# A change to a kernel

A Trainium2 kernel in raw Bass. Each change is traced through the code before it is run; then its result is given, and at the end why.

## The inputs

From the reference program:

~~~python
kernel_name = 'mk_xattn_seq_d2_seqx_r8_9f6288'
~~~

The reference program's inputs, by name, type and shape:

~~~text
x: float32 [8, 128, 256]
ctx_2048: float32 [8, 128, 256]
mask_Bx1xSxS2_ff0: float32 [8, 1, 128, 128]
mask_BxS2_ik0: int32 [8, 128]
L0_xattn_Wq: float32 [256, 256]
L0_xattn_bq: float32 [256]
L0_xattn_Wk: float32 [256, 64]
L0_xattn_bk: float32 [64]
L0_xattn_Wv: float32 [256, 64]
L0_xattn_bv: float32 [64]
L0_xattn_Wo: float32 [256, 256]
L0_xattn_bo: float32 [256]
L0_xattn_gamma: float32 [256]
L0_xattn_beta: float32 [256]
L1_xattn_q_w: float32 [256, 256]
L1_xattn_q_b: float32 [256]
L1_xattn_kv_w: float32 [256, 512]
L1_xattn_kv_b: float32 [512]
L1_xattn_out_w: float32 [256, 256]
L1_xattn_out_b: float32 [256]
L1_xattn_postnorm_w: float32 [256]
L1_xattn_mlp_w1: float32 [256, 1024]
L1_xattn_mlp_b1: float32 [1024]
L1_xattn_mlp_w2: float32 [1024, 256]
L1_xattn_mlp_b2: float32 [256]
~~~

## The kernel

This version passes the check below. Parts that the changes do not touch are left out, as marked.

~~~python
from contextlib import ExitStack
import concourse.bass as bass
from concourse import mybir
F32 = mybir.dt.float32
BF16 = mybir.dt.bfloat16
I32 = mybir.dt.int32
ALU = mybir.AluOpType
ACT = mybir.ActivationFunctionType
AX = mybir.AxisListType
NB, S, H = 8, 128, 256
T = NB * S
HC = H // 128
NH0, KV0, D0 = 32, 8, 8
G0 = NH0 // KV0
# ... lines 15 to 20 stand in the diff
BANKS = 8
LOWEST = -3.0e38
MASKED = -1.0e30
UNITS = 2 * NB
# ... lines 25 to 34 stand in the diff
            return ctx.enter_context(nc.sbuf_tensor(name, shape, dt))
        def bank(name):
# ... lines 37 to 46 stand in the diff
        probs = sb("probs", [128, 2, BANKS * 512])
        x_cols = probs[:, 1, 0:HC * T].rearrange("p (c t) -> p c t", c=HC)
        c_cols = probs[:, 1, HC * T:2 * HC * T].rearrange("p (c t) -> p c t", c=HC)
        wq0_sb, wo0_sb = sb("wq0_sb", [128, HC, H]), sb("wo0_sb", [128, HC, H])
        wk0_sb = sb("wk0_sb", [128, HC, KV0 * D0])
# ... lines 52 to 71 stand in the diff
        v1_ones = sb("v1_ones", [128, 2, 2, NH1, 32])
        mask_all = sb("mask_all", [128, NB, S])
        mask_rows = sb("mask_rows", [128, 2, S])
        mask_sb = sb("mask_sb", [128, 2, S])
        resid0 = sb("resid0", [128, NB, H])
# ... lines 77 to 84 left out
        y, y_scaled = sb("y", [128, H]), sb("y_scaled", [128, H])
        stats, mean_var = sb("stats", [128, 6]), sb("mean_var", [128, 2])
        mean_sq, spread, inv_std = sb("mean_sq", [128, 1]), sb("spread", [128, 1]), sb("inv_std", [128, 1])
        normed = sb("normed", [128, 2, H])
# ... lines 89 to 91 left out
        normed_cols = sb("normed_cols", [128, HC, T])
        result = sb("result", [128, 2, H])
        s1_bank = [bank("s1_bank0"), bank("s1_bank1")]
# ... lines 95 to 111 stand in the diff
        ld_mask, ld_resid, mask_ready, mask_rows_ready = (sem(n) for n in (
            "ld_mask", "ld_resid", "mask_ready", "mask_rows_ready"))
        resid0_ready = sem("resid0_ready")
        s1_ready, max_ready, neg_ready, neg_rest_ready, neg_mid_ready, max_split, maxT_ready, max_cols_sb = (sem(n) for n in (
            "s1_ready", "max_ready", "neg_ready", "neg_rest_ready", "neg_mid_ready", "max_split", "maxT_ready", "max_cols_sb"))
        max_rows = sem("max_rows")
        s2_ready, p_ready, pv_ready, o_sb, oT_ready, inv_ready, attn_ready = (sem(n) for n in (
            "s2_ready", "p_ready", "pv_ready", "o_sb", "oT_ready", "inv_ready", "attn_ready"))
        attnT_ready, attnT_sb, wo_ready, y_ready, moments, spread_ready, std_ready = (sem(n) for n in (
            "attnT_ready", "attnT_sb", "wo_ready", "y_ready", "moments", "spread_ready", "std_ready"))
        bn_done, scaled_ready, normed_ready, resid12_ready = (sem(n) for n in (
            "bn_done", "scaled_ready", "normed_ready", "resid12_ready"))
        xT_ready, xT_sb = sem("xT_ready"), sem("xT_sb")
        h_mm, h_ready, mlp_mm, result_ready = sem("h_mm"), sem("h_ready"), sem("mlp_mm"), sem("result_ready")
        stored = [sem("stored0"), sem("stored1")]
        passed, stacks_ones = sem("passed"), sem("stacks_ones")
        rows_one, rows_set, query_row_set = sem("rows_one"), sem("rows_set"), sem("query_row_set")
# ... lines 129 to 143 left out
        def need(eng, semaphore, count):
            if not isinstance(count, int) or count > 0:
# ... lines 146 to 151 stand in the diff
            if layer == 0:
                n = (u - par) * (16 * 6 // 2) + 16 * 6
            else:
                n = (u - par - NB) * (16 * 7 // 2) + (16 * 6 * NB // 2 + 16 * 7)
            need(eng, stack_ld[par][half], n)
# ... lines 157 to 217 stand in the diff
                    n8 = 8 * S
                    k_halves = k_stack[:, par, :].rearrange("r (c x) -> r c x", c=2)
                    for first, part, n in PAIRS:
# ... lines 221 to 227 stand in the diff
                    sp.dma_start(k_stack[MASK_ROW:MASK_ROW + 1, par, cols],
                                 key_bias_dram[at(b), :].rearrange("o (a s) -> o a s", a=1).broadcast_to([1, 8, S])).then_inc(stack_ld[par][half], 16)
            for j in range(3):
                store_job(j)
            sp.wait_ge(stacks_init, 1)
# ... lines 233 to 259 stand in the diff
                if i_is(i, -1):
                    sp.wait_ge(key_bias_ready, 1)
                    sp.dma_start(key_bias_dram, key_bias[:, :]).then_inc(key_bias_stored, 16)
# ... lines 263 to 270 stand in the diff
                sp.wait_ge(result_ready, b + 1)
                sp.dma_start(out[b], result[:, b % 2, :]).then_inc(stored[b % 2], 16)
            for par in range(2):
                sp.wait_ge(stored[par], 16 * NB // 2)
        @block.gpsimd
        def _(pool):
            pool.sem_inc(resid12_ready, 3)
            pool.memset(ident[:, :], 0.0).then_inc(zeroed, 1)
            pool.wait_ge(zeroed, 1)
            pool.affine_select(out=ident[:, :], in_=ident[:, :], compare_op=ALU.not_equal, fill=1.0,
# ... lines 281 to 296 stand in the diff
                    need(pool, max_ready, (i + 1) * BANKS)
                    alone(pool)
                    pool.tensor_copy(mask_rows[:, par, :], mask_all[:, at(i + 2), :].rearrange("q o s -> q (o s)")).then_inc(mask_rows_ready, 1)
                if l1 == 0:
                    need(pool, s2_ready, i * BANKS)
                    alone(pool)
# ... lines 303 to 311 stand in the diff
                    if l2 == 0:
                        pool.wait_ge(vctx_sb, NB)
                        pool.tensor_copy(v0_ones[:, par, :, 0:D0],
                                         v_ctx[:, at(i), 0:KV0 * D0].rearrange("p o (k d) -> p (o k) d", d=D0)).then_inc(v_ready, 1)
                    else:
                        pool.tensor_copy(v1_ones[:, par, 0, :, 0:D1],
                                         v_ctx[:, at(i - NB), KV0 * D0:].rearrange("p o (k d) -> p (o k) d", d=D1))
                        pool.wait_ge(vlat_sb, i - NB + 1)
# ... lines 320 to 337 stand in the diff
                    if lpv == 0:
                        pool.tensor_scalar(spread[:, :], mean_var[:, 1:2], EPS, None, ALU.add).then_inc(spread_ready, 1)
# ... lines 340 to 345 left out
        def _(pe):
            def project(out_ap, w, cols, m, n):
                for c in range(HC):
# ... lines 349 to 365 stand in the diff
                                   start=(c == 0), stop=(c == HC - 1))
                mm.then_inc(vctx_mm, 1)
# ... lines 368 to 384 left out
            def maxima_turned(u, layer, lpr):
# ... lines 386 to 396 left out
                pe.matmul(m0_bank[0:3 * heads, 0:S], neg_parts[:, 0:3 * heads], ident_bf[:, :], start=True, stop=True).then_inc(maxT_ready, 1)
            def pass2(u, par, layer, k):
# ... lines 399 to 406 stand in the diff
                    if k == 0:
# ... lines 408 to 419 left out
                mm.then_inc(s2_ready, 1)
            def values(u, par, layer, half):
# ... lines 422 to 427 stand in the diff
                        kv = 4 * half + j
                        mm = pe.matmul(pv_bank[32 * j:32 * j + 32, :], v0_ones[:, par, kv, :], probs[:, par, kv * 512:(kv + 1) * 512],
# ... lines 430 to 478 left out
            def latent_keys(b):
                for m in range(HC):
                    mm = project(m0_bank[:, m * S:(m + 1) * S], wk1_sb, lambda c: latent_cols[:, c, :], m, 128)
                mm.then_inc(job_mm, 1)
            def latent_values(b):
                pe.wait_ge(job_staged, b * 2 + JOBS0 + 1)
# ... lines 485 to 493 stand in the diff
                for k in range(BANKS):
                    if l2 is not None:
# ... lines 496 to 498 left out
                    if k == 3 and lpr == 0:
# ... lines 500 to 508 stand in the diff
                        if k in (0, 2):
                            values(i - 1, 1 - par, lpv, k // 2)
# ... lines 511 to 520 left out
                    if k == 6 and lpv is not None:
# ... lines 522 to 578 stand in the diff
                last.then_inc(job_staged, 1)
# ... lines 580 to 598 left out
            def result_out(u, layer):
                act.wait_ge(xT_ready, u + 3)
                src = m0_bank[:, 0:H].rearrange("p (m t) -> p m t", m=HC)
                if layer == 0:
                    need(act, vlat_mm, u + 1)
# ... lines 604 to 616 stand in the diff
                act.activation(k_stack[96:128, par, n0:n1], some.broadcast_to([32, n1 - n0]), ACT.Identity,
                               scale=0.0, bias=1.0).then_inc(rows_one, 1)
# ... lines 619 to 621 left out
            def step(i, par, lay):
                l1, l2, lpv, lpr, lld = lay
                if i_is(i, 0) or i_is(i, 1):
                    constant_rows(par)
# ... lines 626 to 633 stand in the diff
                        values_out(i - 1, lpv, k // 2)
# ... lines 635 to 638 left out
                    if k == (7 if i_is(i, -1) else 5) and l1 is not None:
# ... lines 640 to 687 stand in the diff
                    need(dve, max_split, u)
# ... lines 689 to 736 left out
            def split_maxima(u, layer):
# ... lines 738 to 748 left out
                dve.tensor_tensor(part[2], rest_of_max, part[1], ALU.subtract).then_inc(max_split, 1)
            def norm(u, par, layer):
                dve.wait_ge(std_ready, u + 1)
# ... lines 752 to 770 stand in the diff
                        maxima(i + 1, 1 - par, l1, 2 * k)
# ... lines 772 to 787 left out
                if i_is(i, -1):
                    dve.wait_ge(ld_keym, 16)
                    dve.tensor_scalar(key_bias[:, :], key_mask_sb[:, :], 0.0, MASKED, ALU.is_equal, ALU.mult).then_inc(key_bias_ready, 1)
            iterate(dve, step)
            for b in range(NB):
# ... lines 793 to 806 stand in the diff
    from concourse.bass_utils import run_bass_kernel_spmd
    a = {k: np.asarray(v) for k, v in inputs.items()}
    def cols(w):
        return np.ascontiguousarray(w.reshape(-1, 128, w.shape[1]).transpose(1, 0, 2))
    def tokens(v):
        return cols(v.reshape(T, H).T)
    def d_major(w, heads, d):
        return w.reshape(-1, heads, d).transpose(0, 2, 1).reshape(-1, heads * d)
    kv_w = a["L1_xattn_kv_w"].reshape(H, NH1, D1, 2)
# ... lines 816 to 836 stand in the diff
    for name, v in arrays.items():
# ... lines 838 to 844 left out
~~~

## The check

Each version is built for the chip and then run in the instruction-level simulator with its race detector on. The run must end, and the outputs must be finite and agree with the reference within bounds. A version can fail by a data race, a semaphore race, a deadlock, NaN or inf, wrong values, a read of memory that it has not written, or a refusal by the build. The simulator fills memory that was never written with NaN and refuses most reads of bytes that still belong to an earlier tile.

## Change 1, to the kernel above

~~~diff
--- before.py
+++ after.py
@@ -15,6 +15,8 @@
 NH1, D1 = 16, 16
 F = 4 * H
 FC = F // 128
+BIAS_VALUES = HC + 1 + HC + HC + FC
+ROW_VALUES = KV0 * D0 + H + 6 * H
 SCALE0 = float(D0) ** -0.5
 SCALE1 = 1.0 / D1
 EPS = 1e-6
@@ -25,10 +27,14 @@
 MASK_ROW, MAX_ROW, ROWS = 96, 97, 100
 HALF_COL1 = (8 * S, 0)
 PAIRS = ((0, 0, 3), (3, 1, 2), (5, 2, 1))
-STORED0 = 3 * 16 + 2 * 48
-JOBS0 = 10
-def cross_attention_layers(nc, xT, x, cT, mask, key_mask, wq0, bq0, wk0, bk0, wv0, bv0, wo0, bo0, gamma, beta,
-                           wq1, bq1, wk1, bk1, wv1, bv1, wo1, bo1, post_w, w1, b1, w2, b2, out):
+JOB = [(kind, m, b, n) for b, n in ((0, 1), (1, 3), (4, 4)) for kind, m in (("q0", 0), ("q0", 1), ("k0", 0))]
+JOB += [("k1", m, b, 4) for b in (0, 4) for m in range(2)]
+JOBS0 = len(JOB)
+JOBS_L0 = 9
+JOB_BUFS = 3
+HIDDEN_AT = {(16, 0): (0,), (16, 2): (1,), (16, 3): (2,), (16, 6): (3,), (16, 7): (4,), (17, 0): (5, 6), (17, 7): (7,)}
+STORED0 = [16 * len(range(n, JOBS0, JOB_BUFS)) for n in range(JOB_BUFS)]
+def cross_attention_layers(nc, xT, x, cT, mask, key_mask, biases, rows, wq0, wk0, wv, wo0, wq1, wk1, wo1, w1, w2, out):
     ctx = ExitStack()
     with ctx:
         def sb(name, shape, dt=F32):
@@ -37,10 +43,10 @@
             return ctx.enter_context(nc.psum_tensor(name, [128, 512], F32))
         def sem(name):
             return ctx.enter_context(nc.semaphore(name))
-        q0_parts = nc.dram_tensor("q0_parts", [2, 3, NB // 2, H, S], BF16, kind="Internal").ap()
-        k0_parts = nc.dram_tensor("k0_parts", [2, 3, NB // 2, KV0 * D0, S], BF16, kind="Internal").ap()
+        q0_parts = nc.dram_tensor("q0_parts", [NB, 3, H, S], BF16, kind="Internal").ap()
+        k0_parts = nc.dram_tensor("k0_parts", [NB, 3, KV0 * D0, S], BF16, kind="Internal").ap()
         q1_parts = nc.dram_tensor("q1_parts", [NB, 3, H, S], BF16, kind="Internal").ap()
-        k1_parts = nc.dram_tensor("k1_parts", [NB, 2, 3, H, S], BF16, kind="Internal").ap()
+        k1_parts = nc.dram_tensor("k1_parts", [2, NB, 3, H, S], BF16, kind="Internal").ap()
         key_bias_dram = nc.dram_tensor("key_bias_dram", [NB, S], BF16, kind="Internal").ap()
         q_stack = sb("q_stack", [128, 2, NH0 * S], BF16)
         k_stack = sb("k_stack", [128, 2, 2 * NH1 * S], BF16)
@@ -52,20 +58,19 @@
         wv_sb = sb("wv_sb", [128, HC, KV0 * D0 + H])
         wq1_sb, wk1_sb, wo1_sb = (sb(n, [128, HC, H]) for n in ("wq1_sb", "wk1_sb", "wo1_sb"))
         w1_sb, w2_sb = sb("w1_sb", [128, HC, F]), sb("w2_sb", [128, FC, H])
-        bq0_sb, bq1_sb, bk1_sb = (sb(n, [128, HC]) for n in ("bq0_sb", "bq1_sb", "bk1_sb"))
-        bk0_sb, b1_sb = sb("bk0_sb", [KV0 * D0, 1]), sb("b1_sb", [128, FC])
-        bv_row = sb("bv_row", [128, KV0 * D0 + H])
-        bo0_row, gamma_row, beta_row, bo1_row, post_row, b2_row = (
-            sb(n, [128, H]) for n in ("bo0_row", "gamma_row", "beta_row", "bo1_row", "post_row", "b2_row"))
+        biases_sb = sb("biases_sb", [128, BIAS_VALUES])
+        bq0_sb, bk0_sb, bq1_sb, bk1_sb, b1_sb = pieces(biases_sb, (HC, 1, HC, HC, FC))
+        rows_sb = sb("rows_sb", [128, ROW_VALUES])
+        bv_row, bo0_row, gamma_row, beta_row, bo1_row, post_row, b2_row = pieces(rows_sb, (KV0 * D0 + H,) + 6 * (H,))
         ident = sb("ident", [128, 128])
         minus_half = sb("minus_half", [128, 1])
         key_mask_sb = sb("key_mask_sb", [NB, S], I32)
         key_bias = sb("key_bias", [NB, S], BF16)
-        staged = sb("staged", [128, 2, 512])
-        rest = sb("rest", [128, 2, 512])
-        part_store = sb("part_store", [128, 2, 3 * 512], BF16)
-        parts = part_store[:, :, :].rearrange("c n (p x) -> c n p x", p=3)
-        parts_lat = part_store[:, :, 0:3 * H].rearrange("c n (p x) -> c n p x", p=3)
+        staged = sb("staged", [128, JOB_BUFS, 512])
+        rest = sb("rest", [128, JOB_BUFS, 512])
+        part_store = sb("part_store", [128, JOB_BUFS, 4 * 3 * S], BF16)
+        staged_lat, rest_lat = staged[:, 1:3, 0:H], rest[:, 1:3, 0:H]
+        parts_lat = part_store[:, 1:3, 0:3 * H].rearrange("c n (p x) -> c n p x", p=3)
         v_ctx = sb("v_ctx", [128, NB, KV0 * D0 + H])
         v_lat = sb("v_lat", [128, NB, H])
         v0_ones = sb("v0_ones", [128, 2, KV0, 32])
@@ -95,17 +100,18 @@
         s2_bank = [bank("s2_bank0"), bank("s2_bank1")]
         pv_bank, ot_bank = bank("pv_bank"), bank("ot_bank")
         m0_bank, m1_bank = bank("m0_bank"), bank("m1_bank")
-        job_bank = [s2_bank[0], s2_bank[1], pv_bank, ot_bank]
+        h_bank, o_bank = s1_bank + s2_bank, [m0_bank, m1_bank, pv_bank, ot_bank]
+        job_bank = [ot_bank, s2_bank[0], s2_bank[1], pv_bank]
         ld_wq0, ld_wk0, ld_wk1, ld_wv = (sem(n) for n in ("ld_wq0", "ld_wk0", "ld_wk1", "ld_wv"))
-        ld_x = [sem("ld_x0"), sem("ld_x1")]
-        ld_c = [sem("ld_c0"), sem("ld_c1")]
+        ld_x = {0: sem("ld_x0"), 1: sem("ld_x1"), 4: sem("ld_x4")}
+        ld_c = {0: sem("ld_c0"), 1: sem("ld_c1"), 4: sem("ld_c4")}
         ld_bias, ld_rows, ld_wo0, ld_w1l, ld_mlp, ld_keym = (sem(n) for n in (
             "ld_bias", "ld_rows", "ld_wo0", "ld_w1l", "ld_mlp", "ld_keym"))
         consts, bias_scaled, stacks_init, zeroed = sem("consts"), sem("bias_scaled"), sem("stacks_init"), sem("zeroed")
         key_bias_ready, key_bias_stored = sem("key_bias_ready"), sem("key_bias_stored")
         job_mm, job_staged, job_rest, job_mid, job_split = (sem(n) for n in (
             "job_mm", "job_staged", "job_rest", "job_mid", "job_split"))
-        job_stored = [sem("job_stored0"), sem("job_stored1")]
+        job_stored = [sem(f"job_stored{n}") for n in range(JOB_BUFS)]
         vctx_mm, vctx_sb, vlat_mm, vlat_sb, v_ready = (sem(n) for n in (
             "vctx_mm", "vctx_sb", "vlat_mm", "vlat_sb", "v_ready"))
         stack_ld = [[sem(f"stack_ld{par}{half}") for half in range(2)] for par in range(2)]
@@ -146,6 +152,12 @@
                 eng.wait_ge(semaphore, count)
         def alone(eng):
             eng.sem_inc(passed, 1)
+        def job_views(j):
+            kind, m, b, n = JOB[j]
+            rows = KV0 * D0 if kind == "k0" else 128
+            whole = [t[0:rows, j % JOB_BUFS, 0:n * S].rearrange("c (b t) -> c b t", b=n) for t in (staged, rest)]
+            part = part_store[0:rows, j % JOB_BUFS, 0:n * 3 * S].rearrange("c (b p t) -> c b p t", b=n, p=3)
+            return whole[0], whole[1], [part[:, :, p, :] for p in range(3)]
         def at(u, size=1):
             return bass.ds(u, size)
         def stack_need(eng, u, par, layer, half):
@@ -157,61 +169,53 @@
         block = ctx.enter_context(nc.Block())
         @block.sync
         def _(sp):
-            sp.dma_start(wq0_sb[:, :, :], wq0).then_inc(ld_wq0, 16)
-            for half in range(2):
-                sp.dma_start(x_cols[:, :, half * 512:(half + 1) * 512], xT[:, :, half * 512:(half + 1) * 512]).then_inc(ld_x[half], 16)
-                if half == 0:
-                    sp.dma_start(bq0_sb[:, :], bq0).then_inc(ld_bias, 16)
-                    sp.dma_start(bk0_sb[:, :], bk0).then_inc(ld_bias, 16)
-                    sp.dma_start(bq1_sb[:, :], bq1).then_inc(ld_bias, 16)
-                    sp.dma_start(bk1_sb[:, :], bk1).then_inc(ld_bias, 16)
-                    sp.dma_start(wk0_sb[:, :, :], wk0).then_inc(ld_wk0, 16)
-                sp.dma_start(c_cols[:, :, half * 512:(half + 1) * 512], cT[:, :, half * 512:(half + 1) * 512]).then_inc(ld_c[half], 16)
-            sp.dma_start(wk1_sb[:, :, :], wk1).then_inc(ld_wk1, 16)
-            sp.dma_start(wv_sb[:, :, 0:KV0 * D0], wv0).then_inc(ld_wv, 16)
-            sp.dma_start(wv_sb[:, :, KV0 * D0:], wv1).then_inc(ld_wv, 16)
+            def load_columns(b, n):
+                cols = slice(b * S, (b + n) * S)
+                sp.dma_start(x_cols[:, :, cols], xT[:, :, cols]).then_inc(ld_x[b], 16)
+                if b == 0:
+                    sp.dma_start(wq0_sb[:, :, :], wq0).then_inc(ld_wq0, 16)
+                sp.dma_start(c_cols[:, :, cols], cT[:, :, cols]).then_inc(ld_c[b], 16)
+            sp.dma_start(biases_sb[:, :], biases).then_inc(ld_bias, 16)
+            load_columns(0, 1)
+            sp.dma_start(wk0_sb[:, :, :], wk0).then_inc(ld_wk0, 16)
+            load_columns(1, 3)
+            load_columns(4, 4)
             def store_job(j):
-                kind, m, half = JOB[j]
+                kind, m, b, n = JOB[j]
                 rows = KV0 * D0 if kind == "k0" else 128
+                dst = {"q0": q0_parts, "k0": k0_parts, "k1": k1_parts[0]}[kind]
                 sp.wait_ge(job_split, j + 1)
-                src = parts[0:rows, j % 2, :, :]
-                if kind == "k1":
-                    for p in range(3):
-                        sp.dma_start(k1_parts[4 * half:4 * half + 4, 0, p, m * 128:(m + 1) * 128, :].rearrange("b c t -> c b t"),
-                                     src[:, p, :].rearrange("c (b t) -> c b t", b=4)).then_inc(job_stored[j % 2], 16)
-                else:
-                    dst = k0_parts[half, :, :, :, :] if kind == "k0" else q0_parts[half, :, :, m * 128:(m + 1) * 128, :]
-                    sp.dma_start(dst.rearrange("p b c t -> c (p b) t"),
-                                 src.rearrange("c p (b t) -> c (p b) t", b=4)).then_inc(job_stored[j % 2], 16)
+                sp.dma_start(dst[b:b + n, :, m * 128:m * 128 + rows, :].rearrange("b p c t -> c (b p) t"),
+                             part_store[0:rows, j % JOB_BUFS, 0:n * 3 * S].rearrange("c (x t) -> c x t", t=S)).then_inc(job_stored[j % JOB_BUFS], 16)
             def store_latents(b):
                 for n in range(2):
-                    dst = q1_parts[at(b), :, :, :] if n == 0 else k1_parts[at(b), 1, :, :, :]
+                    dst = q1_parts[at(b), :, :, :] if n == 0 else k1_parts[1, at(b), :, :, :]
                     sp.wait_ge(job_split, b * 2 + (JOBS0 + 1 + n))
                     alone(sp)
                     sp.dma_start(dst.rearrange("o p (m c) t -> c (o p m) t", c=128),
-                                 parts_lat[:, n, :, :].rearrange("c p (m t) -> c (p m) t", m=HC)).then_inc(job_stored[n], 16)
+                                 parts_lat[:, n, :, :].rearrange("c p (m t) -> c (p m) t", m=HC)).then_inc(job_stored[n + 1], 16)
             def load_stack(v, par, layer, half):
                 need(sp, s2_ready, (v - 2) * BANKS + 4 * (half + 1))
                 alone(sp)
                 if layer == 0:
-                    early = isinstance(v, int) and v < 4
-                    sp.wait_ge(job_stored[0], 16 * (2 if early else 3))
-                    sp.wait_ge(job_stored[1], 16 * (1 if early else 3))
+                    done = (1 if v == 0 else 2 if v < 4 else 3) if isinstance(v, int) else 3
+                    for n in range(JOB_BUFS):
+                        sp.wait_ge(job_stored[n], 16 * done)
                     alone(sp)
                     qn, kn = 16 * S, 4 * S
-                    which = 0 if early else 1
                     for first, part, n in PAIRS:
-                        src = q0_parts[which, part:part + 1, at(v - 4 * which), :, :].rearrange("o c (d h) t -> (o c) d (h t)", d=D0)
+                        src = q0_parts[at(v), part:part + 1, :, :].rearrange("o c (d h) t -> (o c) d (h t)", d=D0)
                         sp.dma_start(q_stack[first * D0:(first + n) * D0, par, half * qn:(half + 1) * qn],
                                      src[:, :, half * qn:(half + 1) * qn].broadcast_to([n, D0, qn])).then_inc(stack_ld[par][half], 16)
-                        src = k0_parts[which, 0:n, at(v - 4 * which), :, :].rearrange("c o (d h) t -> (o c) d (h t)", d=D0)
+                        src = k0_parts[at(v), 0:n, :, :].rearrange("o c (d h) t -> (o c) d (h t)", d=D0)
                         sp.dma_start(k_stack[first * D0:(first + n) * D0, par, half * kn:(half + 1) * kn],
                                      src[:, :, half * kn:(half + 1) * kn]).then_inc(stack_ld[par][half], 16)
                 else:
                     b = v - NB
                     sp.wait_ge(rows_set, 2)
-                    sp.wait_ge(job_stored[0], b * 16 + (STORED0 + 16))
-                    sp.wait_ge(job_stored[1], b * 16 + (STORED0 + 16))
+                    sp.wait_ge(job_stored[0], STORED0[0])
+                    sp.wait_ge(job_stored[1], b * 16 + (STORED0[1] + 16))
+                    sp.wait_ge(job_stored[2], b * 16 + (STORED0[2] + 16))
                     alone(sp)
                     first_col = HALF_COL1[half]
                     cols = slice(first_col, first_col + 8 * S)
@@ -221,7 +225,7 @@
                         src = q1_parts[at(b), part:part + 1, :, :].rearrange("o c (d h) t -> (o c) d (h t)", d=D1)
                         sp.dma_start(q_stack[first * D1:(first + n) * D1, par, cols],
                                      src[:, :, half * n8:(half + 1) * n8].broadcast_to([n, D1, n8])).then_inc(stack_ld[par][half], 16)
-                        src = k1_parts[at(b), :, 0:n, :, :].rearrange("o a c (d h) t -> (o c) d a (h t)", d=D1)
+                        src = k1_parts[:, at(b), 0:n, :, :].rearrange("a o c (d h) t -> (o c) d a (h t)", d=D1)
                         sp.dma_start(k_halves[first * D1:(first + n) * D1, :, cols],
                                      src[:, :, :, half * n8:(half + 1) * n8]).then_inc(stack_ld[par][half], 16)
                     sp.wait_ge(key_bias_stored, 16)
@@ -233,27 +237,28 @@
             load_stack(0, 0, 0, 0)
             sp.dma_start(mask_all[:, :, :], mask.rearrange("b q s -> q b s")).then_inc(ld_mask, 16)
             load_stack(0, 0, 0, 1)
+            sp.dma_start(wv_sb[:, :, :], wv).then_inc(ld_wv, 16)
+            sp.dma_start(wk1_sb[:, :, :], wk1).then_inc(ld_wk1, 16)
+            sp.dma_start(rows_sb[:, :], rows.broadcast_to([128, ROW_VALUES])).then_inc(ld_rows, 16)
             for j in range(3, 6):
                 store_job(j)
+            sp.wait_ge(stacks_init, 2)
+            for half in range(2):
+                load_stack(1, 1, 0, half)
+            for j in range(6, JOBS_L0):
+                store_job(j)
             sp.dma_start(key_mask_sb[:, :], key_mask).then_inc(ld_keym, 16)
-            sp.dma_start(wo0_sb[:, :, :], wo0).then_inc(ld_wo0, 16)
-            sp.dma_start(bv_row[:, 0:KV0 * D0], bv0.broadcast_to([128, KV0 * D0])).then_inc(ld_rows, 16)
-            sp.dma_start(bv_row[:, KV0 * D0:], bv1.broadcast_to([128, H])).then_inc(ld_rows, 16)
-            for row, src in ((bo0_row, bo0), (gamma_row, gamma), (beta_row, beta), (bo1_row, bo1), (post_row, post_w), (b2_row, b2)):
-                sp.dma_start(row[:, :], src.broadcast_to([128, H])).then_inc(ld_rows, 16)
             sp.dma_start(resid0[:, :, :], x.rearrange("b q c -> q b c")).then_inc(ld_resid, 16)
-            for j in range(6, JOBS0):
-                store_job(j)
             def step(i, par, lay):
                 l1, l2, lpv, lpr, lld = lay
-                if lld is not None:
+                if lld is not None and not i_is(i, -1):
                     load_stack(i + 2, par, lld, 0)
                 if l1 is not None:
                     sp.wait_ge(max_cols_sb, i + 2)
                     heads = NH1 if l1 else NH0
                     sp.dma_start(q_stack[MAX_ROW:MAX_ROW + 3, 1 - par, 0:heads * S],
                                  max_cols[0:3 * heads, :]).then_inc(max_rows, 16)
-                if lld is not None:
+                if lld is not None and not i_is(i, -1):
                     load_stack(i + 2, par, lld, 1)
                 if lpr == 0:
                     store_latents(i - 2)
@@ -263,8 +268,10 @@
                     sp.dma_start(wq1_sb[:, :, :], wq1).then_inc(ld_w1l, 16)
                     sp.dma_start(wo1_sb[:, :, :], wo1).then_inc(ld_w1l, 16)
                 if i_is(i, 0):
+                    sp.dma_start(wo0_sb[:, :, :], wo0).then_inc(ld_wo0, 16)
+                    for j in range(JOBS_L0, JOBS0):
+                        store_job(j)
                     sp.dma_start(w1_sb[:, :, :], w1).then_inc(ld_mlp, 16)
-                    sp.dma_start(b1_sb[:, :], b1).then_inc(ld_mlp, 16)
                     sp.dma_start(w2_sb[:, :, :], w2).then_inc(ld_mlp, 16)
             iterate(sp, step)
             for b in range(NB):
@@ -281,16 +288,25 @@
                                base=0, pattern=[[-1, 128]], channel_multiplier=1).then_inc(consts, 1)
             pool.wait_ge(consts, 1)
             pool.tensor_copy(ident_bf[:, :], ident[:, :]).then_inc(consts, 1)
-            pool.wait_ge(ld_bias, 64)
-            pool.tensor_scalar(bq0_sb[:, :], bq0_sb[:, :], SCALE0, None, ALU.mult).then_inc(bias_scaled, 1)
-            pool.tensor_scalar(bq1_sb[:, :], bq1_sb[:, :], SCALE1, None, ALU.mult).then_inc(bias_scaled, 1)
+            pool.wait_ge(ld_bias, 16)
+            pool.tensor_scalar(bq0_sb, bq0_sb, SCALE0, None, ALU.mult).then_inc(bias_scaled, 1)
+            pool.tensor_scalar(bq1_sb, bq1_sb, SCALE1, None, ALU.mult).then_inc(bias_scaled, 1)
             pool.memset(minus_half[:, :], -0.5).then_inc(consts, 1)
             pool.memset(v0_ones[:, :, :, :], 1.0).then_inc(consts, 1)
             pool.memset(v1_ones[:, :, :, :, :], 1.0).then_inc(consts, 1)
+            def split(j):
+                staged_b, rest_b, part = job_views(j)
+                pool.wait_ge(job_staged, j + 1)
+                pool.wait_ge(job_split, j)
+                pool.tensor_tensor(rest_b, staged_b, part[0], ALU.subtract).then_inc(job_rest, 1)
+                pool.wait_ge(job_rest, j + 1)
+                pool.tensor_copy(part[1], rest_b).then_inc(job_mid, 1)
+                pool.wait_ge(job_mid, j + 1)
+                pool.tensor_tensor(part[2], rest_b, part[1], ALU.subtract).then_inc(job_split, 1)
             pool.wait_ge(ld_mask, 16)
             pool.tensor_copy(mask_rows[:, 0, :], mask_all[:, 0, :]).then_inc(mask_rows_ready, 1)
             pool.wait_ge(consts, 5)
-            pool.wait_ge(ld_rows, 128)
+            pool.wait_ge(ld_rows, 16)
             def step(i, par, lay):
                 l1, l2, lpv, lpr, lld = lay
                 if lld == 0:
@@ -303,9 +319,11 @@
                     pool.wait_ge(ld_mask, 16)
                     pool.tensor_copy(mask_sb[:, 1 - par, :], mask_all[:, at(i + 1), :].rearrange("q o s -> q (o s)")).then_inc(mask_ready, 1)
                 if i_is(i, -1):
+                    for j in range(JOBS_L0, JOBS_L0 + 2):
+                        split(j)
                     pool.wait_ge(ld_resid, 16)
                     for b in range(NB):
-                        pool.tensor_tensor(resid0[:, b, :], resid0[:, b, :], bo0_row[:, :], ALU.add).then_inc(resid0_ready, 1)
+                        pool.tensor_tensor(resid0[:, b, :], resid0[:, b, :], bo0_row, ALU.add).then_inc(resid0_ready, 1)
                 if l2 is not None:
                     need(pool, pv_ready, (i - 1) * 2)
                     alone(pool)
@@ -320,18 +338,21 @@
                         alone(pool)
                         pool.tensor_copy(v1_ones[:, par, 1, :, 0:D1],
                                          v_lat[:, at(i - NB), :].rearrange("p o (k d) -> p (o k) d", d=D1)).then_inc(v_ready, 1)
+                if i_is(i, 0):
+                    for j in range(JOBS_L0 + 2, JOBS0):
+                        split(j)
                 if lpr == 0:
                     pool.wait_ge(normed_ready, i - 1)
                     for resid, row in ((resid1, bo1_row), (resid2, b2_row)):
                         pool.tensor_tensor(resid[:, at(i - 2), :].rearrange("p o c -> p (o c)"), normed[:, par, :],
-                                           row[:, :], ALU.add).then_inc(resid12_ready, 1)
+                                           row, ALU.add).then_inc(resid12_ready, 1)
                     for n in range(2):
                         j = (i - 2) * 2 + JOBS0 + n
                         pool.wait_ge(job_rest, j + 1)
                         alone(pool)
-                        pool.tensor_copy(parts_lat[:, n, 1, :], rest[:, n, 0:H]).then_inc(job_mid, 1)
+                        pool.tensor_copy(parts_lat[:, n, 1, :], rest_lat[:, n, :]).then_inc(job_mid, 1)
                         pool.wait_ge(job_mid, j + 1)
-                        pool.tensor_tensor(parts_lat[:, n, 2, :], rest[:, n, 0:H], parts_lat[:, n, 1, :], ALU.subtract).then_inc(job_split, 1)
+                        pool.tensor_tensor(parts_lat[:, n, 2, :], rest_lat[:, n, :], parts_lat[:, n, 1, :], ALU.subtract).then_inc(job_split, 1)
                 if lpv is not None:
                     pool.wait_ge(moments, i)
                     alone(pool)
@@ -349,17 +370,17 @@
                     mm = pe.matmul(out_ap, w[:, c, m * 128:m * 128 + n], cols(c), start=(c == 0), stop=(c == HC - 1))
                 return mm
             def job(j):
-                kind, m, half = JOB[j]
+                kind, m, b, n = JOB[j]
                 pe.wait_ge({"q0": ld_wq0, "k0": ld_wk0, "k1": ld_wk1}[kind], 16)
-                pe.wait_ge((ld_x if kind == "q0" else ld_c)[half], 16)
+                pe.wait_ge((ld_x if kind == "q0" else ld_c)[b], 16)
                 need(pe, job_staged, j - 3)
                 w = {"q0": wq0_sb, "k0": wk0_sb, "k1": wk1_sb}[kind]
                 src = x_cols if kind == "q0" else c_cols
                 rows = KV0 * D0 if kind == "k0" else 128
-                project(job_bank[j % 4][0:rows, :], w, lambda c: src[:, c, half * 512:(half + 1) * 512], m, rows).then_inc(job_mm, 1)
+                project(job_bank[j % 4][0:rows, 0:n * S], w, lambda c: src[:, c, b * S:(b + n) * S], m, rows).then_inc(job_mm, 1)
             def ctx_values(b):
                 if b == 0:
-                    pe.wait_ge(ld_wv, 32)
+                    pe.wait_ge(ld_wv, 16)
                 need(pe, vctx_sb, b - 1)
                 for c in range(HC):
                     mm = pe.matmul((m0_bank, m1_bank)[b % 2][:, 0:KV0 * D0 + H], c_cols[:, c, b * S:(b + 1) * S], wv_sb[:, c, :],
@@ -399,8 +420,7 @@
                 if k == 0:
                     pe.wait_ge(max_rows, u * 16 + 16)
                     if isinstance(u, int) and u == 0:
-                        pe.wait_ge(job_staged, JOBS0)
-                        pe.wait_ge(query_row_set, 2)
+                        pe.wait_ge(job_staged, JOBS0 - 2)
                 need(pe, p_ready, u * BANKS + (k - 1))
                 dst = s2_bank[k % 2]
                 if layer == 0:
@@ -422,6 +442,8 @@
                 pe.wait_ge(p_ready, u * BANKS + 4 * (half + 1))
                 if half == 0:
                     pe.wait_ge(v_ready, u + 1)
+                    if isinstance(u, int) and u == 0:
+                        pe.wait_ge(job_staged, JOBS0)
                 need(pe, o_sb, u * 2 + half)
                 if layer == 0:
                     for j in range(4):
@@ -485,9 +507,34 @@
                 for c in range(HC):
                     mm = pe.matmul(m1_bank[:, 0:H], latent_cols[:, c, :], wv_sb[:, c, KV0 * D0:], start=(c == 0), stop=(c == HC - 1))
                 mm.then_inc(vlat_mm, 1)
+            def hidden(n):
+                half, m = n // FC, n % FC
+                if n == 0:
+                    pe.wait_ge(ld_mlp, 32)
+                    pe.wait_ge(max_ready, UNITS * BANKS)
+                    pe.wait_ge(p_ready, UNITS * BANKS)
+                if m == 0:
+                    pe.wait_ge(xT_sb, NB + (half + 1) * NB // 2)
+                need(pe, h_ready, n - 3)
+                project(h_bank[n % 4][:, :], w1_sb, lambda c: normed_cols[:, c, half * 512:(half + 1) * 512], m, 128).then_inc(h_mm, 1)
+            def mlp_out(b):
+                if b == 0:
+                    pe.wait_ge(h_ready, FC)
+                    pe.wait_ge(y_ready, UNITS)
+                    pe.wait_ge(xT_sb, UNITS)
+                    pe.wait_ge(o_sb, 2 * UNITS)
+                    pe.wait_ge(attn_ready, 2 * UNITS)
+                if b == NB // 2:
+                    pe.wait_ge(h_ready, 2 * FC)
+                need(pe, result_ready, b - 3)
+                values = probs[:, b // 4, :].rearrange("p (m t) -> p m t", m=FC)
+                for m in range(FC):
+                    mm = pe.matmul(o_bank[b % 4][:, 0:H], values[:, m, (b % 4) * S:(b % 4 + 1) * S], w2_sb[:, m, :],
+                                   start=(m == 0), stop=(m == FC - 1))
+                mm.then_inc(mlp_mm, 1)
             pe.sem_inc(xT_ready, 2)
             pe.sem_inc(vlat_mm, 1)
-            for j in range(6):
+            for j in range(JOBS_L0):
                 job(j)
             def step(i, par, lay):
                 l1, l2, lpv, lpr, lld = lay
@@ -500,9 +547,9 @@
                         latent_queries(i - 2)
                     if i_is(i, -1):
                         pass1(0, 0, 0, k)
-                        if k < JOBS0 - 6:
-                            job(6 + k)
                         ctx_values(k)
+                        if k % 2:
+                            job(JOBS_L0 + k // 2)
                     elif l1 is not None and k < 4:
                         pass1(i + 1, 1 - par, l1, 2 * k)
                     if lpv is not None:
@@ -522,57 +569,41 @@
                         attention_turned(i - 1, l1 is not None)
                     if k == 7 and lpv is not None:
                         out_projection(i - 1, lpv, lpr)
+                    for n in HIDDEN_AT.get((i, k), ()) if isinstance(i, int) else ():
+                        hidden(n)
             iterate(pe, step)
-            pe.wait_ge(ld_mlp, 48)
-            pe.wait_ge(xT_sb, UNITS)
-            h_bank = [s1_bank[0], s1_bank[1], s2_bank[0], s2_bank[1]]
-            for n in range(2 * FC):
-                half, m = n // FC, n % FC
-                need(pe, h_ready, n - 3)
-                if n == 0:
-                    pe.wait_ge(max_ready, UNITS * BANKS)
-                    pe.wait_ge(p_ready, UNITS * BANKS)
-                project(h_bank[n % 4][:, :], w1_sb, lambda c: normed_cols[:, c, half * 512:(half + 1) * 512], m, 128).then_inc(h_mm, 1)
-            o_bank = [m0_bank, m1_bank, pv_bank, ot_bank]
-            for b in range(NB):
-                if b == 0:
-                    pe.wait_ge(h_ready, FC)
-                    pe.wait_ge(y_ready, UNITS)
-                    pe.wait_ge(o_sb, 2 * UNITS)
-                    pe.wait_ge(attn_ready, 2 * UNITS)
-                if b == NB // 2:
-                    pe.wait_ge(h_ready, 2 * FC)
-                need(pe, result_ready, b - 3)
-                hidden = probs[:, b // 4, :].rearrange("p (m t) -> p m t", m=FC)
-                for m in range(FC):
-                    mm = pe.matmul(o_bank[b % 4][:, 0:H], hidden[:, m, (b % 4) * S:(b % 4 + 1) * S], w2_sb[:, m, :],
-                                   start=(m == 0), stop=(m == FC - 1))
-                mm.then_inc(mlp_mm, 1)
+            for b in range(NB // 2):
+                mlp_out(b)
+            for n in range(FC, 2 * FC):
+                hidden(n)
+            for b in range(NB // 2, NB):
+                mlp_out(b)
         @block.scalar
         def _(act):
             def stage(j):
-                kind, m, half = JOB[j]
+                kind, m, b, n = JOB[j]
                 rows = KV0 * D0 if kind == "k0" else 128
                 if j == 0:
                     act.wait_ge(bias_scaled, 1)
-                    act.wait_ge(ld_bias, 64)
+                    act.wait_ge(ld_bias, 16)
                 act.wait_ge(job_mm, j + 1)
-                need(act, job_split, j - 1)
-                need(act, job_stored[j % 2], 16 * min(j // 2, 3) + 48 * max(j // 2 - 3, 0))
-                bias = {"q0": bq0_sb[:, m:m + 1], "k0": bk0_sb[:, 0:1], "k1": bk1_sb[:, m:m + 1]}[kind]
+                need(act, job_split, j - 2)
+                need(act, job_stored[j % JOB_BUFS], 16 * (j // JOB_BUFS))
+                bias = {"q0": bq0_sb[:, m:m + 1], "k0": bk0_sb[0:rows], "k1": bk1_sb[:, m:m + 1]}[kind]
                 scale = SCALE0 if kind == "q0" else 1.0
-                src = job_bank[j % 4][0:rows, :]
-                act.activation(staged[0:rows, j % 2, :], src, ACT.Identity, bias=bias, scale=scale)
-                act.activation(parts[0:rows, j % 2, 0, :], src, ACT.Identity, bias=bias, scale=scale).then_inc(job_staged, 1)
+                src = job_bank[j % 4][0:rows, 0:n * S].rearrange("c (b t) -> c b t", b=n)
+                staged_b, _, part = job_views(j)
+                act.activation(staged_b, src, ACT.Identity, bias=bias, scale=scale)
+                act.activation(part[0], src, ACT.Identity, bias=bias, scale=scale).then_inc(job_staged, 1)
             def stage_latents(b, n):
                 j = b * 2 + (JOBS0 + n)
                 act.wait_ge(job_mm, j + 1)
                 act.wait_ge(job_split, j - 1)
-                act.wait_ge(job_stored[n], b * 16 + STORED0)
+                act.wait_ge(job_stored[n + 1], b * 16 + STORED0[n + 1])
                 bias, scale = (bq1_sb, SCALE1) if n == 0 else (bk1_sb, 1.0)
                 src = (m1_bank, m0_bank)[n]
                 for m in range(HC):
-                    act.activation(staged[:, n, m * S:(m + 1) * S], src[:, m * S:(m + 1) * S], ACT.Identity,
+                    act.activation(staged_lat[:, n, m * S:(m + 1) * S], src[:, m * S:(m + 1) * S], ACT.Identity,
                                    bias=bias[:, m:m + 1], scale=scale)
                     last = act.activation(parts_lat[:, n, 0, m * S:(m + 1) * S], src[:, m * S:(m + 1) * S], ACT.Identity,
                                           bias=bias[:, m:m + 1], scale=scale)
@@ -604,13 +635,23 @@
                     act.copy(latent_cols[:, :, :], src).then_inc(xT_sb, 1)
                 else:
                     act.copy(normed_cols[:, :, bass.ds((u - NB) * S, S)], src).then_inc(xT_sb, 1)
-            for j in range(6):
+            def query_rows(par):
+                act.activation(q_stack[96:128, par, :], ident[96:128, 0:1].broadcast_to([32, NH0 * S]), ACT.Identity,
+                               scale=0.0, bias=1.0).then_inc(query_row_set, 1)
+            act.wait_ge(consts, 1)
+            query_rows(0)
+            for j in range(3):
                 stage(j)
-            act.wait_ge(consts, 1)
-            act.wait_ge(stacks_init, 1)
-            for par in range(2):
-                act.activation(q_stack[MASK_ROW:MASK_ROW + 1, par, 0:NH1 * S], ident[96:97, 0:1].broadcast_to([1, NH1 * S]),
-                               ACT.Identity, scale=0.0, bias=1.0).then_inc(query_row_set, 1)
+            query_rows(1)
+            for j in range(3, 6):
+                stage(j)
+            def gelu(n):
+                act.wait_ge(h_mm, n + 1)
+                if n % FC == 0:
+                    act.wait_ge(pv_ready, 2 * UNITS - (2 if n == 0 else 0))
+                half, m = n // FC, n % FC
+                act.activation(probs[:, half, m * 512:(m + 1) * 512], h_bank[n % 4][:, :], ACT.Gelu_apprx_tanh,
+                               bias=b1_sb[:, m:m + 1]).then_inc(h_ready, 1)
             def constant_rows(par):
                 n0, n1 = KV0 * S, 2 * NH1 * S
                 some = ident[96:128, 0:1]
@@ -626,8 +667,10 @@
                 for k in range(BANKS):
                     if l2 is not None:
                         exponentials(i, par, k)
-                    if i_is(i, -1) and k < JOBS0 - 6:
+                    if i_is(i, -1) and k < 5:
                         stage(6 + k)
+                    if i_is(i, 0) and k in (1, 3):
+                        stage(JOBS0 - 2 + k // 2)
                     if k == 2 and lpr is not None:
                         result_out(i - 2, lpr)
                     if k in (0, 2) and lpv is not None:
@@ -640,48 +683,39 @@
                         maxima_out(i + 1, l1)
                     if k == 6 and lpv is not None:
                         attention_out(i - 1)
+                    for n in HIDDEN_AT.get((i, k), ()) if isinstance(i, int) else ():
+                        gelu(n)
             iterate(act, step)
-            for n in range(2 * FC):
-                half, m = n // FC, n % FC
-                act.wait_ge(h_mm, n + 1)
-                if n == 0:
-                    act.wait_ge(pv_ready, 2 * UNITS)
-                    act.wait_ge(ld_mlp, 48)
-                act.activation(probs[:, half, m * 512:(m + 1) * 512], h_bank_of(n, s1_bank, s2_bank)[:, :], ACT.Gelu_apprx_tanh,
-                               bias=b1_sb[:, m:m + 1]).then_inc(h_ready, 1)
+            for n in range(FC, 2 * FC):
+                gelu(n)
         @block.vector
         def _(dve):
-            n = KV0 * S
-            for par in range(2):
+            def init_stacks(par):
+                n = KV0 * S
                 dve.memset(k_stack[0:96, par, 0:n].bitcast(F32), 0.0)
-                last = dve.memset(k_stack[96:128, par, 0:n], 1.0)
-            last.then_inc(stacks_ones, 1)
-            for par in range(2):
-                dve.memset(q_stack[:, par, :].bitcast(F32), 0.0)
-            dve.wait_ge(stacks_ones, 1)
-            for par in range(2):
-                last = dve.memset(k_stack[MASK_ROW:MASK_ROW + 1, par, 0:n].bitcast(F32), 0.0)
-            last.then_inc(stacks_init, 1)
+                dve.memset(k_stack[96:128, par, 0:n], 1.0).then_inc(stacks_ones, 1)
+                dve.memset(q_stack[0:96, par, :].bitcast(F32), 0.0)
+                dve.wait_ge(stacks_ones, par + 1)
+                dve.memset(k_stack[MASK_ROW:MASK_ROW + 1, par, 0:n].bitcast(F32), 0.0).then_inc(stacks_init, 1)
             def split(j):
-                rows = KV0 * D0 if JOB[j][0] == "k0" else 128
-                n = j % 2
+                staged_b, rest_b, part = job_views(j)
                 dve.wait_ge(job_staged, j + 1)
-                dve.tensor_tensor(rest[0:rows, n, :], staged[0:rows, n, :], parts[0:rows, n, 0, :], ALU.subtract).then_inc(job_rest, 1)
+                dve.tensor_tensor(rest_b, staged_b, part[0], ALU.subtract).then_inc(job_rest, 1)
                 dve.wait_ge(job_rest, j + 1)
-                dve.tensor_copy(parts[0:rows, n, 1, :], rest[0:rows, n, :]).then_inc(job_mid, 1)
+                dve.tensor_copy(part[1], rest_b).then_inc(job_mid, 1)
                 dve.wait_ge(job_mid, j + 1)
-                dve.tensor_tensor(parts[0:rows, n, 2, :], rest[0:rows, n, :], parts[0:rows, n, 1, :], ALU.subtract).then_inc(job_split, 1)
+                dve.tensor_tensor(part[2], rest_b, part[1], ALU.subtract).then_inc(job_split, 1)
             def latent_rest(b, n):
                 j = b * 2 + (JOBS0 + n)
                 dve.wait_ge(job_staged, j + 1)
                 dve.wait_ge(job_split, j - 1)
-                dve.tensor_tensor(rest[:, n, 0:H], staged[:, n, 0:H], parts_lat[:, n, 0, :], ALU.subtract).then_inc(job_rest, 1)
+                dve.tensor_tensor(rest_lat[:, n, :], staged_lat[:, n, :], parts_lat[:, n, 0, :], ALU.subtract).then_inc(job_rest, 1)
             def context_values(b):
                 dve.wait_ge(vctx_mm, b + 1)
                 if b == 0:
-                    dve.wait_ge(ld_rows, 128)
+                    dve.wait_ge(ld_rows, 16)
                 n = KV0 * D0 + H
-                dve.tensor_tensor(v_ctx[:, b, :], (m0_bank, m1_bank)[b % 2][:, 0:n], bv_row[:, :], ALU.add).then_inc(vctx_sb, 1)
+                dve.tensor_tensor(v_ctx[:, b, :], (m0_bank, m1_bank)[b % 2][:, 0:n], bv_row, ALU.add).then_inc(vctx_sb, 1)
             def maxima(u, par, layer, k):
                 dve.wait_ge(s1_ready, u * BANKS + (k + 1))
                 if k == 0:
@@ -752,19 +786,23 @@
                 dve.wait_ge(xT_ready, u + 1)
                 if layer == 0:
                     dve.wait_ge(resid12_ready, u * 2 + 1)
-                    dve.scalar_tensor_tensor(y_scaled[:, :], y[:, :], mean_var[:, 0:1], gamma_row[:, :], ALU.subtract, ALU.mult).then_inc(scaled_ready, 1)
+                    dve.scalar_tensor_tensor(y_scaled[:, :], y[:, :], mean_var[:, 0:1], gamma_row, ALU.subtract, ALU.mult).then_inc(scaled_ready, 1)
                     dve.wait_ge(scaled_ready, u + 1)
-                    dve.scalar_tensor_tensor(normed[:, par, :], y_scaled[:, :], inv_std[:, 0:1], beta_row[:, :], ALU.mult, ALU.add).then_inc(normed_ready, 1)
-                else:
-                    dve.scalar_tensor_tensor(normed[:, par, :], y[:, :], inv_std[:, 0:1], post_row[:, :], ALU.mult, ALU.mult).then_inc(normed_ready, 1)
-            for j in range(6):
+                    dve.scalar_tensor_tensor(normed[:, par, :], y_scaled[:, :], inv_std[:, 0:1], beta_row, ALU.mult, ALU.add).then_inc(normed_ready, 1)
+                else:
+                    dve.scalar_tensor_tensor(normed[:, par, :], y[:, :], inv_std[:, 0:1], post_row, ALU.mult, ALU.mult).then_inc(normed_ready, 1)
+            init_stacks(0)
+            for j in range(3):
+                split(j)
+            init_stacks(1)
+            for j in range(3, 6):
                 split(j)
             def step(i, par, lay):
                 l1, l2, lpv, lpr, lld = lay
                 for k in range(BANKS):
                     if i_is(i, -1):
                         maxima(0, 0, 0, k)
-                        if k < JOBS0 - 6:
+                        if k < 3:
                             split(6 + k)
                         context_values(k)
                     elif l1 is not None and k < 4:
@@ -793,14 +831,13 @@
                 dve.wait_ge(mlp_mm, b + 1)
                 need(dve, stored[b % 2], 16 * (b // 2))
                 dve.tensor_tensor(result[:, b % 2, :], [m0_bank, m1_bank, pv_bank, ot_bank][b % 4][:, 0:H], resid2[:, b, :], ALU.add).then_inc(result_ready, 1)
-JOB = [(kind, m, half) for half in range(2) for kind, m in (("q0", 0), ("q0", 1), ("k0", 0))]
-JOB += [("k1", m, half) for half in range(2) for m in range(2)]
+def pieces(tile, widths):
+    starts = [sum(widths[:n]) for n in range(len(widths))]
+    return [tile[:, a:a + w] for a, w in zip(starts, widths)]
 def col1(h):
     return HALF_COL1[h // 8] + (h % 8) * S
 def i_is(i, n):
     return isinstance(i, int) and i == n
-def h_bank_of(n, s1_bank, s2_bank):
-    return [s1_bank[0], s1_bank[1], s2_bank[0], s2_bank[1]][n % 4]
 def kernel(**inputs):
     import numpy as np
     import concourse.bacc as bacc
@@ -816,21 +853,21 @@
     kv_b = a["L1_xattn_kv_b"].reshape(1, NH1, D1, 2)
     def column(v):
         return cols(v.reshape(-1, 1))[:, :, 0]
+    key_bias0 = np.zeros((128, 1), np.float32)
+    key_bias0[:KV0 * D0, 0] = d_major(a["L0_xattn_bk"], KV0, D0)[0]
+    biases = [column(d_major(a["L0_xattn_bq"], NH0, D0)), key_bias0, column(d_major(a["L1_xattn_q_b"], NH1, D1)),
+              column(d_major(kv_b[..., 0].reshape(1, H), NH1, D1)), column(a["L1_xattn_mlp_b1"])]
+    rows = [a["L0_xattn_bv"], kv_b[..., 1], a["L0_xattn_bo"], a["L0_xattn_gamma"], a["L0_xattn_beta"],
+            a["L1_xattn_out_b"], a["L1_xattn_postnorm_w"], a["L1_xattn_mlp_b2"]]
     arrays = {
         "xT": tokens(a["x"]), "x": a["x"], "cT": tokens(a["ctx_2048"]),
         "mask": a["mask_Bx1xSxS2_ff0"].reshape(NB, S, S), "key_mask": a["mask_BxS2_ik0"],
-        "wq0": cols(d_major(a["L0_xattn_Wq"], NH0, D0)), "bq0": column(d_major(a["L0_xattn_bq"], NH0, D0)),
-        "wk0": cols(d_major(a["L0_xattn_Wk"], KV0, D0)), "bk0": d_major(a["L0_xattn_bk"], KV0, D0).reshape(-1, 1),
-        "wv0": cols(a["L0_xattn_Wv"]), "bv0": a["L0_xattn_bv"].reshape(1, -1),
-        "wo0": cols(a["L0_xattn_Wo"]), "bo0": a["L0_xattn_bo"].reshape(1, -1),
-        "gamma": a["L0_xattn_gamma"].reshape(1, -1), "beta": a["L0_xattn_beta"].reshape(1, -1),
-        "wq1": cols(d_major(a["L1_xattn_q_w"], NH1, D1)), "bq1": column(d_major(a["L1_xattn_q_b"], NH1, D1)),
-        "wk1": cols(d_major(kv_w[..., 0].reshape(H, H), NH1, D1)), "bk1": column(d_major(kv_b[..., 0].reshape(1, H), NH1, D1)),
-        "wv1": cols(kv_w[..., 1].reshape(H, H)), "bv1": kv_b[..., 1].reshape(1, H),
-        "wo1": cols(a["L1_xattn_out_w"]), "bo1": a["L1_xattn_out_b"].reshape(1, -1),
-        "post_w": a["L1_xattn_postnorm_w"].reshape(1, -1),
-        "w1": cols(a["L1_xattn_mlp_w1"]), "b1": column(a["L1_xattn_mlp_b1"]),
-        "w2": cols(a["L1_xattn_mlp_w2"]), "b2": a["L1_xattn_mlp_b2"].reshape(1, -1),
+        "biases": np.concatenate(biases, axis=1), "rows": np.concatenate([v.reshape(1, -1) for v in rows], axis=1),
+        "wq0": cols(d_major(a["L0_xattn_Wq"], NH0, D0)), "wk0": cols(d_major(a["L0_xattn_Wk"], KV0, D0)),
+        "wv": cols(np.concatenate([a["L0_xattn_Wv"], kv_w[..., 1].reshape(H, H)], axis=1)),
+        "wo0": cols(a["L0_xattn_Wo"]), "wq1": cols(d_major(a["L1_xattn_q_w"], NH1, D1)),
+        "wk1": cols(d_major(kv_w[..., 0].reshape(H, H), NH1, D1)), "wo1": cols(a["L1_xattn_out_w"]),
+        "w1": cols(a["L1_xattn_mlp_w1"]), "w2": cols(a["L1_xattn_mlp_w2"]),
     }
     nc = bacc.Bacc("TRN2", target_bir_lowering=False, num_devices=1)
     args, feed = [], {}
~~~

### Trace

1. The diff in order.
   - Constants: `JOB` becomes three column blocks (1, 3 and 4 batches) plus k1. `JOBS0 = len(JOB)`, `JOBS_L0 = 9`, `JOB_BUFS = 3`, and `STORED0` is a list.
   - DRAM: `q0_parts`, `k0_parts` and `k1_parts` are reshaped.
   - SBUF: biases and rows are packed; `staged`, `rest` and `part_store` get three slots.
   - PSUM: `job_bank` is reordered; `h_bank` and `o_bank` are named.
   - Semaphores: `ld_x` and `ld_c` are keyed 0, 1, 4; there are three `job_stored`.
   - SP: new load order, new stores and thresholds. `load_stack(1, ...)` is hoisted, and the `wo0` load and stores 9..12 move to step 0.
   - Pool: splits 9..12.
   - PE: nine jobs up front, 9..12 in step -1; `hidden` at steps 16 and 17; `mlp_out`; the `query_row_set` wait is dropped.
   - ACT: `query_rows`, stages 6..10 in step -1 and 11, 12 in step 0, `gelu`.
   - DVE: `init_stacks(par)`, splits 0..8.
   - Host: packed arrays.

2. Job table. Jobs 0-2 cover batch 0, 3-5 cover batches 1-3, 6-8 cover batches 4-7. Jobs 9 and 10 are k1 at b=0; 11 and 12 are k1 at b=4. `JOBS0` is 13. `STORED0` counts slot 0 as {0,3,6,9,12} = 80, slot 1 as {1,4,7,10} = 64 and slot 2 as {2,5,8,11} = 64. Job 9 reads four batches but waits only for `ld_c[0]`. Are batches 1-3 there? Job 5 already waited for `ld_c[1]` on the same PE queue, so they are.

3. Packed operands. Bias widths 2+1+2+2+8 = 15 equal `BIAS_VALUES`. Row widths 320 + 6*256 = 1856 equal `ROW_VALUES`, and the host concatenation follows the same order. The signature order after `key_mask` (biases, rows, wq0, wk0, wv, wo0, wq1, wk1, wo1, w1, w2) equals the dict order. `wv` is [128, 2, 320] in one DMA, and its wait fell from 32 to 16. `ld_rows` and `ld_bias` have one DMA each and waits of 16. `ld_mlp` has two DMAs and `hidden(0)` waits for 32. These agree.

4. Layouts. A store's destination `dst[b:b+n, :, ...]` goes to "c (b p) t"; the batch stride is three part strides, so (b p) merges. The source is (b p t) in `part_store`, at most 4*3*128 = 1536 columns, which is the slot width. The k1 load has `a` as its outer DRAM index and yields [n, 16, 2, 1024], as before.

5. PSUM banks of the jobs. `job_bank[j % 4]` gives 9→s2_bank0, 10→s2_bank1, 11→pv_bank, 12→ot_bank. `pass2(0)` waits `job_staged >= 11`, so both s2 banks have been read. `values(0)` waits for 13, which covers pv and ot. A job waits `job_staged >= j - 3`, so the bank of job j-4 is free.

6. Query rows. Can `pass2(0)` read row 96 before ACT sets it, now that the wait is gone? `query_rows(0)` precedes `stage(0)` on ACT, which the Trainium skill's PSUM page calls a strict FIFO queue, and PE waits for `job_staged` 11 from later ACT instructions. `query_rows(1)` precedes stages 3..5, and `load_stack(1)` waits for 32 on every `job_stored`. DVE's memset now covers only `q_stack[0:96]`, disjoint from ACT's rows. The max-row DMA follows `max_cols_sb`. Ordered.

7. Slots in the prologue. `stage(j)` waits `job_split >= j - 2` (split j-3 is done) and `job_stored[j % 3] >= 16*(j//3)` (store j-3 has landed). Stage 3 needs slot 0 at 16, issued by `store_job(0)`. Stages 6, 7 and 8 need 32, from stores 3, 4 and 5 in the SP prologue. Stages 9 and 10 need 48, from stores 6 and 7, also in the SP prologue, with splits 6 and 7 by DVE at k=0 and 1 of step -1. Step -1 therefore proceeds.

8. Step 0 on ACT. `if i_is(i, 0) and k in (1, 3): stage(JOBS0 - 2 + k // 2)` gives stage 11 at k=1 and stage 12 at k=3. Stage 11 needs `job_stored[2] >= 48`, stores 2, 5 and 8, all in the SP prologue: met. Stage 12 needs `job_stored[0] >= 16 * (12 // 3)` = 64, so the store of job 9 must have landed. Where does SP issue it?

9. Step 0 on SP, in order:
   - `load_stack(2, par, 0, 0)`, with `need(sp, s2_ready, (v - 2) * BANKS + 4 * (half + 1))` = 4;
   - `sp.wait_ge(max_cols_sb, i + 2)` = 2;
   - `load_stack(2, par, 0, 1)` with `s2_ready >= 8`;
   - only then the `i_is(i, 0)` block: the `wo0` load and `store_job(9)` to `store_job(12)`.
   
   Before that block slot 0 has received only stores 0, 3 and 6, a total of 48.

10. Can `s2_ready` reach 8 while ACT stands at stage 12? `pass2(0, k)` has `need(pe, p_ready, u * BANKS + (k - 1))`, so bank 7 needs `p_ready >= 6`. ACT runs `exponentials(0, par, k)` before the stage inside each k, so standing in k=3 it has issued k = 0..3, a `p_ready` of 4. PE can pass k=5 (needs 4) and stops at k=6 (needs 5). At most six banks signal, below 8. SP cannot pass `load_stack(2, ..., 1)`.

11. A second link closes the same loop. `max_cols_sb >= 2` means unit 1's maxima are in `max_cols`, because the next line copies `max_cols` into unit 1's stack. ACT calls `maxima_out(i + 1, l1)` at k=5 of step 0, after stage 12. Its body is left out, but the argument of step 10 does not need it.

12. Could anything else raise `job_stored[0]` to 64? `store_latents` now increments `job_stored[n + 1]`, slots 1 and 2 only. Could `need` skip the wait? 64 is a positive int, so it waits. Could the block be absent from step 0? It is guarded by the same `i_is(i, 0)` that places stages 11 and 12. The cycle is: ACT stage 12 → store 9 on SP → `s2_ready` 8 on PE → `p_ready` 6 on ACT, behind stage 12.

13. Latents. `stage_latents(b, n)` waits `job_stored[n + 1] >= b*16 + 64`, and `load_stack` for layer 1 waits for 80 on slot 0 and b*16 + 80 on the others. The counts agree. Pool's split 12 precedes its step-1 `spread_ready`, which DVE's later norm chain follows, so `job_rest` is not met early.

14. Tail. `hidden(0..7)` at steps 16 and 17 waits `xT_sb >= 12`, then `h_ready >= n - 3`; `gelu(0)` waits `pv_ready >= 30`, so unit 14's half of `probs` is free. PE and ACT place each n at the same k after their other work. No fault shows there, and execution would not reach it.

15. Weighing. Layouts, counts and banks hold. The cycle in step 0 depends on no timing: ACT at k=3 waits for a store that SP issues only after PE needs later exponentials from that same ACT queue. No race or wrong value was found earlier. The forecast is a hang in step 0.

Verdict before the run: it deadlocks (chance of passing: 3 in 100).

### Result

The version deadlocked.

~~~text
DeadlockException: Deadlock detected!
simulate(): machine quiescent with 29 timeline(s) still parked — deadlock:
  core 0 I-1361: parked on SemWait { wait: SyncWait { sync_type: semaphore, id: 154, ant_name: Some("p_ready"), wait_mode: sem_ge_imm, wait_value: Some(5), wait_reg: None }, receive_overhead_ns: 29 }
  core 0 I-150: parked on SemWait { wait: SyncWait { sync_type: semaphore, id: 151, ant_name: Some("max_cols_sb"), wait_mode: sem_ge_imm, wait_value: Some(2), wait_reg: None }, receive_overhead_ns: 0 }
  core 0 I-3299: parked on SemWait { wait: SyncWait { sync_type: semaphore, id: 127, ant_name: Some("job_stored0"), wait_mode: sem_ge_imm, wait_value: Some(64), wait_reg: None }, receive_overhead_ns: 8 }
[cut]
~~~

## Trying a fix

Steps 8 to 12 found it: `job_stored0` at 64 is `stage(12)` awaiting store 9, `p_ready` at 5 is PE at bank 6, and `max_cols_sb` at 2 is SP before that store. Stores 9 and 10 belong in step -1, where Pool already splits both jobs.

~~~diff
--- before.py
+++ after.py
@@ -266,9 +266,11 @@
                     sp.wait_ge(key_bias_ready, 1)
                     sp.dma_start(key_bias_dram, key_bias[:, :]).then_inc(key_bias_stored, 16)
+                    for j in range(JOBS_L0, JOBS_L0 + 2):
+                        store_job(j)
                     sp.dma_start(wq1_sb[:, :, :], wq1).then_inc(ld_w1l, 16)
                     sp.dma_start(wo1_sb[:, :, :], wo1).then_inc(ld_w1l, 16)
                 if i_is(i, 0):
                     sp.dma_start(wo0_sb[:, :, :], wo0).then_inc(ld_wo0, 16)
-                    for j in range(JOBS_L0, JOBS0):
+                    for j in range(JOBS_L0 + 2, JOBS0):
                         store_job(j)
                     sp.dma_start(w1_sb[:, :, :], w1).then_inc(ld_mlp, 16)
~~~

Stages 9 and 10 and their Pool splits run in step -1 and wait for nothing that SP issues later, so store 9 lands without any step-0 progress and `job_stored[0]` reaches 64. Stores 11 and 12 stay in step 0, after splits that no longer wait on them. Semaphore totals and each queue's store order are unchanged. The remaining risk is a second fault in the latents or the tail, which the hang hid. Chance of passing: 83 in 100.

The patched version passed the check.

The run confirms that moving stores 9 and 10 cures the cycle, and step 0, the latents and the tail finish in the simulator; no chip ran it. Of the change only the place of stores 9 and 10 in step 0 is given up, and the `wq1` and `wo1` loads and `load_stack(2, ...)` now queue behind those stores' waits. The forecast's "splits that no longer wait on them" is false: split 12 waited, through stage 12, for store 9, not for stores 11 or 12.

## Why change 1 failed

The deciding rule comes from the code: a wait must not need an increment queued behind a wait that depends on it. The earlier passing kernel staged every job of `JOB` by step -1 and issued every `store_job` before `iterate(sp, step)`, which kept the cycle out. A chip would hang too: these are ordinary semaphore waits in in-order instruction streams, and the Trainium skill's page on hangs names unsatisfiable waits as a cause.

The trace in hindsight. The forecast was right, and steps 8 to 12 decided it. Step 12 draws the loop through `s2_ready` 8, while the message shows SP parked one wait earlier, on the link of step 11. Both waits are in the code, but the body of `maxima_out`, which step 11 takes to raise `max_cols_sb`, is left out; the parked wait fits it. Step 6 is closed: ACT is a strict FIFO queue, and the increments waited for there, `job_staged` 11 and `max_cols_sb`, sit on ACT compute instructions later than `query_rows`, so they cover it. The patched version passed without a wait on `query_row_set` before the max-row DMA, so the check did not need one. Step 10 took one `p_ready` count per `exponentials` call from a left-out body, which the parked value fits. Step 13's ordering of `job_rest` rests on left-out lines. The patched version ran through the latents of step 13 and the tail of step 14, and neither showed a fault.

To carry over. When staging slots are renumbered, or stores or the waits for them move on their queues, find for each slot-reuse wait the store that meets it, and check that no wait ahead of that store on its queue needs, directly or through other queues, work behind the reuse wait.
